# A change to a kernel

A Trainium2 kernel in raw Bass. Each change is traced through the code before it is run; then its result is given, and at the end why.

## The inputs

From the reference program:

~~~python
kernel_name = 'mk_adaln_d1_jaxref_r8_66064e'
_drawn_inputs = setup_inputs
def setup_inputs(seed: int=0):
    np.random.seed(seed)
    _w = jnp.asarray
    def _L0_attn_setup():
        import jax, jax.numpy as jnp
        import numpy as np
        H = 16
        def _split_heads(t):
            B, N, D = t.shape
            return t.reshape(B, N, H, D // H).transpose(0, 2, 1, 3)
        key = jax.random.key(seed)
        ks = jax.random.split(key, 9)
        B, N, D = (4, 512, 128)
        mk = lambda k, shape: jax.random.normal(k, shape, dtype=jnp.float32) * 0.02
        return {'x': jax.random.normal(ks[0], (B, N, D), dtype=jnp.float32), 'Wq': mk(ks[1], (D, D)), 'bq': mk(ks[2], (D,)), 'Wk': mk(ks[3], (D, D)), 'bk': mk(ks[4], (D,)), 'Wv': mk(ks[5], (D, D)), 'bv': mk(ks[6], (D,)), 'Wo': mk(ks[7], (D, D)), 'bo': mk(ks[8], (D,))}
    _L0_attn_in = _L0_attn_setup()
    def _L0_ffn_setup():
        import jax, jax.numpy as jnp
        import numpy as np
        D = 128
        E = 8
        K = 2
        DF = 512
        B, S = (2, 256)
        EPS_LN = 1e-05
        EPS_TOPK = 1e-08
        def _xavier(key, shape, fan_in, fan_out, dtype=jnp.float32):
            bound = float(np.sqrt(6.0 / (fan_in + fan_out)))
            return jax.random.uniform(key, shape, dtype, -bound, bound)
        key = jax.random.key(seed)
        kx, kg, k1, k2 = jax.random.split(key, 4)
        return {'x': jax.random.normal(kx, (B, S, D), jnp.float32), 'gamma': jnp.ones((D,), jnp.float32), 'beta': jnp.zeros((D,), jnp.float32), 'Wg': _xavier(kg, (E, D), D, E), 'bg': jnp.zeros((E,), jnp.float32), 'W1': _xavier(k1, (E, DF, D), D, DF), 'b1': jnp.zeros((E, DF), jnp.float32), 'W2': _xavier(k2, (E, D, DF), DF, D), 'b2': jnp.zeros((E, D), jnp.float32)}
    _L0_ffn_in = _L0_ffn_setup()
    _L0_c = _w((lambda *s: np.random.randn(*s).astype(np.float32) * 0.05)(8, 128))
    _L0_wmod = _w((lambda *s: np.random.randn(*s).astype(np.float32) * 0.05)(128, 6 * 128) * 128 ** (-0.5))
    _d = {'L0_attn_x': _L0_attn_in['x'], 'L0_attn_Wq': _L0_attn_in['Wq'], 'L0_attn_bq': _L0_attn_in['bq'], 'L0_attn_Wk': _L0_attn_in['Wk'], 'L0_attn_bk': _L0_attn_in['bk'], 'L0_attn_Wv': _L0_attn_in['Wv'], 'L0_attn_bv': _L0_attn_in['bv'], 'L0_attn_Wo': _L0_attn_in['Wo'], 'L0_attn_bo': _L0_attn_in['bo'], 'L0_ffn_gamma': _L0_ffn_in['gamma'], 'L0_ffn_beta': _L0_ffn_in['beta'], 'L0_ffn_Wg': _L0_ffn_in['Wg'], 'L0_ffn_bg': _L0_ffn_in['bg'], 'L0_ffn_W1': _L0_ffn_in['W1'], 'L0_ffn_b1': _L0_ffn_in['b1'], 'L0_ffn_W2': _L0_ffn_in['W2'], 'L0_ffn_b2': _L0_ffn_in['b2'], 'L0_c': _L0_c, 'L0_wmod': _L0_wmod}
    _x0 = _d['L0_attn_x']
    _d['L0_attn_x'] = jax.random.normal(jax.random.fold_in(jax.random.key(seed), 1), (8, 512, 128), dtype=_x0.dtype)
    del _x0
    return _d
def setup_inputs(seed=0):
    import zlib
    import numpy as np
    out = dict(_drawn_inputs(seed))
    spreads = {'L0_ffn_gamma': (1.0, 0.2),
     'L0_ffn_beta': (0.0, 0.307),
     'L0_ffn_bg': (0.0, 0.529),
     'L0_ffn_b1': (0.0, 0.526),
     'L0_ffn_b2': (0.0, 0.432)}
    factors = {'L0_attn_Wq': 8.0,
     'L0_attn_bq': 8.0,
     'L0_attn_Wv': 8.0,
     'L0_attn_bv': 8.0,
     'L0_attn_Wo': 8.0,
     'L0_attn_bo': 8.0}
    for name, (base, spread) in spreads.items():
        noise = np.random.default_rng([zlib.crc32(name.encode()), seed]).standard_normal(out[name].shape)
        drawn = base * np.exp(spread * noise) if base else spread * noise
        out[name] = jnp.asarray(drawn.astype(out[name].dtype))
    for name, factor in factors.items():
        out[name] = (out[name] * factor).astype(out[name].dtype)
    return out
~~~

## The kernel

This version passes the check below.

~~~python
from contextlib import ExitStack
import concourse.bass as bass
from concourse import mybir
F32 = mybir.dt.float32
F32R = mybir.dt.float32r
ACT = mybir.ActivationFunctionType
ALU = mybir.AluOpType
AX = mybir.AxisListType
P = 128
NB = 8
NJ = 4
TOK = P * NJ
G = 4
NG = NB // G
HEADS, DH = 16, 8
E = 8
CH = 4
NCH = E * CH
LAG = 3
RING = 4
LEAD = 6
STAGES = 30
STEPS = (NB - 1) * LEAD + STAGES
B_STEP = (NB - 1) * LEAD + 16
EARLY = 1
GATES_STEP = (G - 1) * LEAD + STAGES - 1
EPS_LN = 1e-5
EPS_TOPK = 1e-8
S_QK = (DH ** 0.5) ** (-0.25)
ds = bass.ds
def adaln_block(nc, x, wqv, wo, bqv, bo, gb, wg, bg, w12, b1, b2, c_t, wmod, mod_dram, w_dram, out):
    with ExitStack() as ctx:
        def sb(name, shape, dt=F32):
            return ctx.enter_context(nc.sbuf_tensor(name, shape, dt))
        names = {}
        def sem(name):
            names[name] = ctx.enter_context(nc.semaphore(name))
            return names[name]
        X = sb("X", [P, NB * TOK])
        WH = sb("WH", [P, 2 * E * 512], F32R)
        WL = sb("WL", [P, 2 * E * 512], F32R)
        XH = sb("XH", [P, NB * TOK], F32R)
        XL = sb("XL", [P, NB * TOK], F32R)
        ROWS = sb("ROWS", [P, NB, 5, P])
        HH = sb("HH", [P, RING, TOK], F32R)
        HL = sb("HL", [P, RING, TOK], F32R)
        STAGE = sb("STAGE", [P, 2, 512])
        WQV = sb("WQV", [P, 2, P])
        WO = sb("WO", [P, P])
        WG = sb("WG", [P, E])
        B1 = sb("B1", [P, NCH])
        B2 = sb("B2", [P, E])
        GB = sb("GB", [P, 2])
        BQV = sb("BQV", [64, 2, P], F32R)
        ONESR = sb("ONESR", [P, P], F32R)
        BG = sb("BG", [1, E])
        CT = sb("CT", [P, NB])
        SIL = sb("SIL", [P, 4, NB])
        MODT = sb("MODT", [P, 2, NB])
        IDENT = sb("IDENT", [P, P])
        HMASK = sb("HMASK", [P, HEADS, DH])
        NHALF = sb("NHALF", [P, NJ])
        RANK = sb("RANK", [P, E])
        ST = sb("ST", [P, 3, NB * NJ, 6])
        MV = sb("MV", [P, 3, NB * NJ, 2])
        VE = sb("VE", [P, 3, NB * NJ])
        RSTD = sb("RSTD", [P, 3, NB * NJ])
        NMR = sb("NMR", [P, 3, NB * NJ])
        SM = sb("SM", [P, 2, 3, HEADS * NJ])
        CTX = sb("CTX", [P, G, P])
        RDEN = sb("RDEN", [P, 2, G])
        MS = CTX
        GT = sb("GT", [P, 5, G * NJ, E])
        GS = sb("GS", [P, 8, G * NJ])
        WT = sb("WT", [P, P])
        ARENA = sb("ARENA", [P, 5 * G * TOK])
        def area(k):
            return ARENA[:, k * G * TOK:(k + 1) * G * TOK].rearrange("p (i n) -> p i n", i=G)
        XN, HT, V, EX, PR = (area(k) for k in range(5))
        WMOD = ARENA[:, 4 * G * TOK:4 * G * TOK + 6 * P]
        MOD8 = ARENA[0:NB, 4 * G * TOK + 6 * P:4 * G * TOK + 11 * P].rearrange("p (r n) -> p r n", r=5)
        MAG8 = ARENA[0:NB, 3 * G * TOK:3 * G * TOK + 6 * P].rearrange("p (k r n) -> p k r n", k=3, r=2)
        BRAW = ARENA[0:64, 3 * G * TOK + 6 * P:3 * G * TOK + 8 * P].rearrange("p (k n) -> p k n", k=2)
        BO = ARENA[0:NB, 3 * G * TOK + 8 * P:3 * G * TOK + 9 * P]
        ONES = ARENA[:, 3 * G * TOK + 9 * P:3 * G * TOK + 10 * P]
        HF = HT
        ACC, YW, YT, OT = (XN[:, k, :] for k in range(4))
        WB = ARENA[:, 3 * G * TOK:3 * G * TOK + E * TOK].rearrange("p (e n) -> p e n", e=E)
        bank = [ctx.enter_context(nc.psum_tensor(f"bank{k}", [P, 512], F32)) for k in range(8)]
        ld_x = [sem(f"ld_x{b}") for b in range(NB)]
        ld_mod, ld_qv, ld_small, ld_rows = sem("ld_mod"), sem("ld_qv"), sem("ld_small"), sem("ld_rows")
        ld_w = [sem("ld_w0"), sem("ld_w1")]
        s_const, s_pc, s_zero, s_es, s_sil, s_bqv, s_modp, s_modt, s_mod8p, s_mod8, s_dset, st_mod = (
            sem(n) for n in ("s_const", "s_pc", "s_zero", "s_es", "s_sil", "s_bqv", "s_modp", "s_modt", "s_mod8p",
                             "s_mod8", "s_dset", "st_mod"))
        (s_st, s_mv, s_ve, s_rstd) = ([sem(f"{n}{k}") for k in range(3)] for n in ("s_st", "s_mv", "s_ve", "s_rstd"))
        s_nmr = {k: sem(f"s_nmr{k}") for k in (0, 2)}
        (s_xn1, s_xg, s_xn1t, s_h1, s_q, s_v, s_mx, s_qs, s_vc, s_e, s_sm, s_rc, s_p, s_kx, s_pt, s_ptc, s_ctx, s_ct,
         s_m, s_ms, s_att, s_x1, s_xn2, s_t2, s_h2, s_xn3, s_xn3t, s_xf, s_xh, s_xl, s_lg, s_wt, s_wtc,
         s_r1, s_res) = (sem(n) for n in (
             "s_xn1", "s_xg", "s_xn1t", "s_h1", "s_q", "s_v", "s_mx", "s_qs", "s_vc", "s_e", "s_sm", "s_rc", "s_p",
             "s_kx", "s_pt", "s_ptc", "s_ctx", "s_ct", "s_m", "s_ms", "s_att", "s_x1", "s_xn2", "s_t2", "s_h2",
             "s_xn3", "s_xn3t", "s_xf", "s_xh", "s_xl", "s_lg", "s_wt", "s_wtc", "s_r1", "s_res"))
        s_qc, s_top, s_gz, s_gez, s_gate, s_w = sem("s_qc"), sem("s_top"), sem("s_gz"), sem("s_gez"), sem("s_gate"), sem("s_w")
        s_wh, s_wl = sem("s_wh"), sem("s_wl")
        st_w = [sem("st_w0"), sem("st_w1")]
        s_pre, s_gelu, s_hl, s_used, s_yread, s_acc, s_yt, s_ytt, s_o1, s_res2, st_out = (
            sem(n) for n in ("s_pre", "s_gelu", "s_hl", "s_used", "s_yread", "s_acc", "s_yt", "s_ytt", "s_o1",
                             "s_res2", "st_out"))
        ld_wb = [sem(f"ld_wb{e}") for e in range(E)]
        block = ctx.enter_context(nc.Block())
        x_p = x.rearrange("b (p j) d -> p b (j d)", j=NJ)
        out_p = out.rearrange("b (p j) d -> p b (j d)", j=NJ)
        heads = "p (m k) -> p m k"
        def tok(t, j):
            return t[:, j * P:(j + 1) * P]
        def per_token(t):
            return t.rearrange("p (j d) -> p j d", j=NJ)
        def at_step(t, engine_stages):
            for b in range(NB):
                stage = engine_stages.get(t - b * LEAD)
                if stage is not None:
                    stage(b)
        def first_statistics(t):
            return [t + 1] if t < NB - 1 else []
        def early_chunks(t):
            return range(EARLY * (t - B_STEP), EARLY * (t - B_STEP + 1)) if t >= B_STEP else range(0)
        LATE = EARLY * (STEPS - B_STEP)
        def weights_of_step(t):
            k = (t - 12) // 2
            return [k] if (t - 12) % 2 == 0 and 0 <= k < 2 * E else []
        def xs(b):
            return slice(b * TOK, (b + 1) * TOK)
        @block.sync
        def _(sp):
            sp.dma_start(CT[:], c_t).then_inc(ld_mod, 16)
            sp.dma_start(WMOD, wmod).then_inc(ld_mod, 16)
            for b in range(NB):
                sp.dma_start(X[:, b * TOK:(b + 1) * TOK], x_p[:, b, :]).then_inc(ld_x[b], 16)
            def weight_load(k):
                if k >= 2:
                    sp.wait_ge(s_wl, k - 1)
                sp.dma_start(STAGE[:, k % 2, :], w12[:, k * 512:(k + 1) * 512]).then_inc(ld_w[k % 2], 16)
            def gates_load(e):
                sp.dma_start(per_token(WB[:, e, :]), w_dram[0:1, :, e, :].to_broadcast([P, NJ, P])).then_inc(ld_wb[e], 16)
            weight_load(0)
            weight_load(1)
            sp.wait_ge(s_mod8, 1)
            sp.dma_start(mod_dram, MOD8[:]).then_inc(st_mod, 16)
            sp.wait_ge(st_mod, 16)
            sp.dma_start(ROWS[:], mod_dram.unsqueeze(0).to_broadcast([P, NB, 5, P])).then_inc(ld_rows, 16)
            for k in range(2, 2 * E):
                weight_load(k)
            sp.wait_ge(st_w[0], 16)
            sp.wait_ge(s_ct, NB)
            for e in range(E // 2):
                gates_load(e)
            sp.wait_ge(s_lg, NB)
            sp.wait_ge(s_xl, NB)
            for e in range(E // 2, E):
                gates_load(e)
            sp.wait_ge(st_w[1], 16)
            with sp.Fori(1, NB) as b:
                for e in range(E):
                    sp.wait_ge(s_yread, (b - 1) * E + e + 1)
                    sp.dma_start(per_token(WB[:, e, :]),
                                 w_dram[ds(b, 1), :, e, :].to_broadcast([P, NJ, P])).then_inc(ld_wb[e], 16)
                    if e == 3:
                        sp.wait_ge(s_res2, b)
                        sp.dma_start(out_p[:, ds(b - 1, 1), :], X[:, ds((b - 1) * TOK, TOK)]).then_inc(st_out, 16)
            sp.wait_ge(s_res2, NB)
            sp.dma_start(out_p[:, NB - 1, :], X[:, (NB - 1) * TOK:NB * TOK]).then_inc(st_out, 16)
            sp.wait_ge(st_out, 16 * NB)
        @block.gpsimd
        def _(pool):
            pl = nc.gpsimd
            pl.memset(IDENT[:], 0.0).then_inc(s_pc, 1)
            pl.memset(HMASK[:], S_QK * S_QK).then_inc(s_pc, 1)
            pl.memset(NHALF[:], -0.5).then_inc(s_pc, 1)
            pl.memset(ONES[:], 1.0).then_inc(s_const, 1)
            pool.wait_ge(s_pc, 3)
            pl.affine_select(out=IDENT[:], in_=IDENT[:], compare_op=ALU.not_equal, fill=1.0, base=0,
                             pattern=[[-1, P]], channel_multiplier=1).then_inc(s_const, 1)
            pl.affine_select(out=HMASK[:], in_=HMASK[:], compare_op=ALU.is_ge, fill=0.0, base=0,
                             pattern=[[-DH, HEADS], [0, DH]], channel_multiplier=1).then_inc(s_pc, 1)
            pool.wait_ge(s_pc, 4)
            pl.affine_select(out=HMASK[:], in_=HMASK[:], compare_op=ALU.is_ge, fill=0.0, base=DH - 1,
                             pattern=[[DH, HEADS], [0, DH]], channel_multiplier=-1).then_inc(s_const, 1)
            def rstd(k, b):
                at = slice(b * NJ, (b + 1) * NJ)
                pool.wait_ge(s_mv[k], b + 1)
                pl.tensor_scalar(VE[:, k, at], MV[:, k, at, 1], EPS_LN, None, ALU.add).then_inc(s_ve[k], 1)
                pool.wait_ge(s_ve[k], b + 1)
                pl.tensor_tensor(RSTD[:, k, at], VE[:, k, at], NHALF[:], ALU.pow).then_inc(s_rstd[k], 1)
            def weight_lo(k):
                pool.wait_ge(s_wh, k + 1)
                at = slice(k * 512, (k + 1) * 512)
                pl.tensor_tensor(WL[:, at], STAGE[:, k % 2, :], WH[:, at].bitcast(F32), ALU.subtract).then_inc(s_wl, 1)
            def first_norm(b):
                rstd(0, b)
            def add_bias(b):
                if b == 0:
                    pool.wait_ge(ld_rows, 16)
                xb = per_token(X[:, xs(b)])
                pool.wait_ge(s_xn1, b + 1)
                pl.tensor_tensor(xb, xb, ROWS[:, b:b + 1, 4, :].to_broadcast([P, NJ, P]), ALU.add).then_inc(s_xg, 1)
            def second_norm(b):
                rstd(1, b)
            def scale_norm(b):
                pool.wait_ge(s_xn2, b + 1)
                pl.tensor_tensor(per_token(V[:, b % G, :]), per_token(XN[:, b % G, :]),
                                 ROWS[:, b:b + 1, 2, :].to_broadcast([P, NJ, P]), ALU.mult).then_inc(s_t2, 1)
            def third_norm(b):
                rstd(2, b)
            def residual(b):
                h2 = per_token(V[:, b % G, :])
                pool.wait_ge(s_xn3, b + 1)
                pl.tensor_tensor(h2, h2, ROWS[:, b:b + 1, 3, :].to_broadcast([P, NJ, P]), ALU.mult).then_inc(s_r1, 1)
                pool.wait_ge(s_r1, b + 1)
                pl.tensor_tensor(X[:, xs(b)], X[:, xs(b)], V[:, b % G, :], ALU.add).then_inc(s_res, 1)
            stages = {10: add_bias, 17: second_norm, 19: scale_norm, 21: third_norm, 26: residual}
            first_norm(0)
            for t in range(STEPS):
                at_step(t, stages)
                for b in first_statistics(t):
                    first_norm(b)
                for k in weights_of_step(t):
                    weight_lo(k)
        @block.scalar
        def _(act):
            act.dma_start(WQV[:], wqv).then_inc(ld_qv, 16)
            act.wait_ge(s_zero, 1)
            for part in (0, 32):
                act.dma_start(BRAW[part:part + 1, :, :], bqv).then_inc(ld_qv, 16)
            act.wait_ge(ld_mod, 32)
            nc.scalar.activation(SIL[:, 0, :], CT[:], ACT.Exp, scale=-1.0).then_inc(s_es, 1)
            for dst, src in ((WO[:], wo), (WG[:], wg), (B1[:], b1), (B2[:], b2), (GB[:], gb),
                             (BO[:], bo.to_broadcast([NB, P])), (BG[:], bg)):
                act.dma_start(dst, src).then_inc(ld_small, 16)
            def norm(k, b, src, done):
                act.wait_ge(s_nmr[k], b + 1)
                for j in range(NJ):
                    a = b * NJ + j
                    last = nc.scalar.activation(tok(XN[:, b % G, :], j), tok(src, j), ACT.Identity,
                                                bias=NMR[:, k, a:a + 1], scale=RSTD[:, k, a:a + 1])
                last.then_inc(done, 1)
            def weight_hi(k):
                act.wait_ge(ld_w[k % 2], (k // 2 + 1) * 16)
                nc.scalar.activation(WH[:, k * 512:(k + 1) * 512], STAGE[:, k % 2, :], ACT.Copy).then_inc(s_wh, 1)
            def gates_store(g):
                act.wait_ge(s_wt, g + 1)
                if g > 0:
                    act.wait_ge(st_w[g - 1], 16)
                nc.scalar.activation(WT[:], bank[7][:, 0:P], ACT.Copy).then_inc(s_wtc, 1)
                act.wait_ge(s_wtc, g + 1)
                act.dma_start(w_dram[g * G:(g + 1) * G].rearrange("b j e p -> (b j e) p"), WT[:]).then_inc(st_w[g], 16)
            def first_norm(b):
                if b >= G:
                    act.wait_ge(s_xn3t, b - G + 1)
                norm(0, b, X[:, xs(b)], s_xn1)
            def modulate(b):
                if b == 0:
                    act.wait_ge(s_modt, 1)
                act.wait_ge(s_xn1t, b + 1)
                nc.scalar.activation(HT[:, b % G, :], bank[0][:], ACT.Identity, bias=MODT[:, 1, b:b + 1],
                                     scale=MODT[:, 0, b:b + 1]).then_inc(s_h1, 1)
            def exponentials(b):
                act.wait_ge(s_v, b + 1)
                if b >= G:
                    act.wait_ge(s_res, b - G + 1)
                nc.scalar.activation(V[:, b % G, :], bank[4][:], ACT.Copy).then_inc(s_vc, 1)
                act.wait_ge(s_qs, b + 1)
                nc.scalar.activation(EX[:, b % G, :], EX[:, b % G, :], ACT.Exp).then_inc(s_e, 1)
            def keys(b):
                act.wait_ge(s_p, b + 1)
                nc.scalar.activation(EX[:, b % G, :], PR[:, b % G, :], ACT.Exp, scale=S_QK).then_inc(s_kx, 1)
            def queries(b):
                act.wait_ge(s_pt, b + 1)
                nc.scalar.activation(HT[:, b % G, :], bank[3][:], ACT.Copy).then_inc(s_qc, 1)
                act.wait_ge(s_qc, b + 1)
                nc.scalar.activation(bank[3][:], bank[3][:], ACT.Exp, scale=S_QK,
                                     accum_out=RDEN[:, 0, b % G:b % G + 1]).then_inc(s_ptc, 1)
            def third_norm(b):
                norm(2, b, V[:, b % G, :], s_xn3)
            def experts_input(b):
                if b == 0:
                    act.wait_ge(ld_small, 112)
                act.wait_ge(s_xn3t, b + 1)
                nc.scalar.activation(PR[:, b % G, :], bank[7][:], ACT.Identity,
                                     bias=GB[:, 1:2], scale=GB[:, 0:1]).then_inc(s_xf, 1)
                act.wait_ge(s_xf, b + 1)
                nc.scalar.activation(XH[:, xs(b)], PR[:, b % G, :], ACT.Copy).then_inc(s_xh, 1)
            def gates_exp(g):
                act.wait_ge(s_gz, (g + 1) * G)
                nc.scalar.activation(GT[:, 1, :, :], GT[:, 0, :, :], ACT.Exp).then_inc(s_gez, 1)
            def gelus(b, chunks, first):
                for n in chunks:
                    slot = n % RING
                    done = b * NCH + n
                    act.wait_ge(s_pre, done + 1)
                    if not (first and n < RING):
                        act.wait_ge(s_used, done - RING + 1)
                    if first and n == 0:
                        act.wait_ge(s_att, NB)
                    nc.scalar.activation(HF[:, slot, :], bank[slot][:], ACT.Gelu, bias=B1[:, n:n + 1])
                    nc.scalar.activation(HH[:, slot, :], bank[slot][:], ACT.Gelu,
                                         bias=B1[:, n:n + 1]).then_inc(s_gelu, 1)
                    if first and n == LATE + 1:
                        gates_exp(NG - 1)
                    if first and n == LATE + 15:
                        gates_store(NG - 1)
            stages = {3: first_norm, 5: modulate, 8: exponentials, 10: keys, 11: queries, 24: third_norm,
                      26: experts_input}
            for t in range(STEPS):
                at_step(t, stages)
                if t == GATES_STEP:
                    gates_exp(0)
                if t == GATES_STEP + 7:
                    gates_store(0)
                for k in weights_of_step(t):
                    weight_hi(k)
                gelus(0, early_chunks(t), True)
            gelus(0, range(LATE, NCH), True)
            with act.Fori(1, NB) as b:
                gelus(b, range(NCH), False)
        @block.tensor
        def _(pe):
            mm = nc.tensor.matmul
            pe.wait_ge(ld_mod, 32)
            pe.wait_ge(s_sil, 1)
            for k, col in ((0, 1), (1, 0)):
                last = mm(bank[0][:, k * NB:(k + 1) * NB], WMOD[:, col * P:(col + 1) * P], SIL[:, 3, :],
                          start=True, stop=True)
            last.then_inc(s_modp, 1)
            mm(bank[2][0:NB, :], SIL[:, 3, :], WMOD[:, 2 * P:6 * P], start=True, stop=True).then_inc(s_mod8p, 1)
            pe.wait_ge(s_const, 3)
            pe.wait_ge(s_modt, 1)
            def transposes(dst, src):
                for j in range(NJ):
                    last = nc.tensor.transpose(tok(dst, j), tok(src, j), IDENT[:])
                return last
            def gates_transpose(g):
                pe.wait_ge(s_w, g + 1)
                pe.wait_ge(s_gz, G + 1 if g == 0 else NB)
                nc.tensor.transpose(bank[7][:, 0:P], GT[:, 4, :, :].rearrange("p a e -> p (a e)"),
                                    IDENT[:]).then_inc(s_wt, 1)
            def transpose_first_norm(b):
                pe.wait_ge(s_xn1, b + 1)
                if b > 0:
                    pe.wait_ge(s_h1, b)
                transposes(bank[0], XN[:, b % G, :]).then_inc(s_xn1t, 1)
            def project(b):
                if b == 0:
                    pe.wait_ge(s_mod8, 1)
                    pe.wait_ge(s_bqv, 2)
                    pe.wait_ge(ld_qv, 48)
                pe.wait_ge(s_h1, b + 1)
                for k, done, read in ((0, s_q, s_qs), (1, s_v, s_vc)):
                    acc = bank[2 + 2 * k]
                    if b > 0:
                        pe.wait_ge(read, b)
                    mm(acc[:], ONESR[0:64, :], BQV[:, k:k + 1, :].to_broadcast([64, NJ, P]),
                       start=True, stop=False, skip_group_check=True)
                    for j in range(NJ):
                        last = mm(tok(acc, j), tok(HT[:, b % G, :], j), WQV[:, k, :], start=False,
                                  stop=(j == NJ - 1), skip_group_check=True)
                    last.then_inc(done, 1)
            def transpose_softmax(b):
                pe.wait_ge(s_p, b + 1)
                if b > 0:
                    pe.wait_ge(s_ptc, b)
                transposes(bank[3], PR[:, b % G, :]).then_inc(s_pt, 1)
            def contexts(b):
                pe.wait_ge(s_kx, b + 1)
                pe.wait_ge(s_vc, b + 1)
                if b > 0:
                    pe.wait_ge(s_ct, b)
                for j in range(NJ):
                    last = mm(bank[1][:, 0:P], tok(V[:, b % G, :], j), tok(EX[:, b % G, :], j), start=(j == 0),
                              stop=(j == NJ - 1))
                last.then_inc(s_ctx, 1)
            def context_wo(b):
                if b == 0:
                    pe.wait_ge(ld_small, 112)
                pe.wait_ge(s_ct, b + 1)
                if b > 0:
                    pe.wait_ge(s_ms, b)
                mm(bank[5][:, 0:P], CTX[:, b % G, :], WO[:], start=True, stop=True).then_inc(s_m, 1)
            def attend(b):
                pe.wait_ge(s_ms, b + 1)
                pe.wait_ge(s_ptc, b + 1)
                if b > 0:
                    pe.wait_ge(s_x1, b)
                for j in range(NJ):
                    last = mm(tok(bank[6], j), tok(HT[:, b % G, :], j), MS[:, b % G, :], start=True, stop=True)
                last.then_inc(s_att, 1)
            def transpose_third_norm(b):
                pe.wait_ge(s_xn3, b + 1)
                if b > 0:
                    pe.wait_ge(s_gz, b)
                if b == G + 1:
                    pe.wait_ge(s_wtc, 1)
                transposes(bank[7], XN[:, b % G, :]).then_inc(s_xn3t, 1)
            def logits(b):
                pe.wait_ge(s_xf, b + 1)
                mm(bank[7][:, 0:NJ * E], ONESR[0:1, :].bitcast(F32), BG[:].unsqueeze(1).to_broadcast([1, NJ, E]),
                   start=True, stop=False, skip_group_check=True)
                for j in range(NJ):
                    last = mm(bank[7][:, j * E:(j + 1) * E], tok(PR[:, b % G, :], j), WG[:], start=False,
                              stop=(j == NJ - 1), skip_group_check=True)
                last.then_inc(s_lg, 1)
            def first_product(b, n, first):
                done = b * NCH + n
                e, c = n // CH, n % CH
                if first and n == 0:
                    pe.wait_ge(s_xl, 1)
                if first and c == 0:
                    pe.wait_ge(s_wl, 2 * (e + 1))
                if not (first and n < RING):
                    pe.wait_ge(s_gelu, done - RING + 1)
                w = slice(e * 1024 + c * P, e * 1024 + (c + 1) * P)
                at = ds(b * TOK, TOK)
                mm(bank[n % RING][:], WH[:, w], XH[:, at], start=True, stop=False)
                mm(bank[n % RING][:], WH[:, w], XL[:, at], start=False, stop=False)
                mm(bank[n % RING][:], WL[:, w], XH[:, at], start=False, stop=True).then_inc(s_pre, 1)
            def second_product(b, n, first):
                done = b * NCH + n
                e, c, slot = n // CH, n % CH, n % RING
                y = bank[4 + e % 2]
                if c == 0 and not (first and e < 2):
                    pe.wait_ge(s_yread, b * E + e - 1)
                w = slice(e * 1024 + 512 + c * P, e * 1024 + 512 + (c + 1) * P)
                pe.wait_ge(s_gelu, done + 1)
                mm(y[:], WH[:, w], HH[:, slot, :], start=(c == 0), stop=False)
                mm(y[:], WL[:, w], HH[:, slot, :], start=False, stop=False)
                pe.wait_ge(s_hl, done + 1)
                mm(y[:], WH[:, w], HL[:, slot, :], start=False, stop=(c == CH - 1)).then_inc(s_used, 1)
            def output_transposes(b):
                pe.wait_ge(s_yt, b + 1)
                transposes(bank[6], YT).then_inc(s_ytt, 1)
            def experts(b, chunks, first):
                for n in chunks:
                    first_product(b, n, first)
                    if n >= LAG:
                        second_product(b, n - LAG, first)
                    elif not first:
                        second_product(b - 1, n - LAG + NCH, False)
                    if n == 7 and not first:
                        output_transposes(b - 1)
                    if first and n == LATE + 13:
                        gates_transpose(NG - 1)
            stages = {4: transpose_first_norm, 6: project, 10: transpose_softmax, 11: contexts, 13: context_wo,
                      15: attend, 25: transpose_third_norm, 27: logits}
            for t in range(STEPS):
                at_step(t, stages)
                if t == GATES_STEP + 6:
                    gates_transpose(0)
                experts(0, early_chunks(t), True)
            experts(0, range(LATE, NCH), True)
            pe.wait_ge(s_xl, NB)
            with pe.Fori(1, NB) as b:
                experts(b, range(NCH), False)
            for n in range(NCH - LAG, NCH):
                second_product(NB - 1, n, False)
            output_transposes(NB - 1)
        @block.vector
        def _(dve):
            v = nc.vector
            v.memset(BRAW[:], 0.0).then_inc(s_zero, 1)
            for e in range(E):
                last = v.memset(RANK[:, e:e + 1], float(E - e))
            last.then_inc(s_dset, 1)
            dve.wait_ge(s_es, 1)
            dve.wait_ge(ld_mod, 32)
            v.tensor_scalar(SIL[:, 1, :], SIL[:, 0, :], 1.0, None, ALU.add).then_inc(s_dset, 1)
            dve.wait_ge(s_dset, 2)
            v.reciprocal(SIL[:, 2, :], SIL[:, 1, :]).then_inc(s_dset, 1)
            dve.wait_ge(s_dset, 3)
            v.tensor_tensor(SIL[:, 3, :], CT[:], SIL[:, 2, :], ALU.mult).then_inc(s_sil, 1)
            def stats(k, b, src):
                for j in range(NJ):
                    last = v.bn_stats(ST[:, k, b * NJ + j, :], tok(src, j))
                last.then_inc(s_st[k], 1)
                dve.wait_ge(s_st[k], b + 1)
                for j in range(NJ):
                    last = v.bn_aggr(MV[:, k, b * NJ + j, :], ST[:, k, b * NJ + j, :])
                last.then_inc(s_mv[k], 1)
            def shift(k, b):
                at = slice(b * NJ, (b + 1) * NJ)
                dve.wait_ge(s_rstd[k], b + 1)
                v.scalar_tensor_tensor(out=NMR[:, k, at], in0=MV[:, k, at, 0], scalar=-1.0, in1=RSTD[:, k, at],
                                       op0=ALU.mult, op1=ALU.mult).then_inc(s_nmr[k], 1)
            def modulation_columns():
                dve.wait_ge(s_modp, 1)
                v.tensor_scalar(MODT[:, 0, :], bank[0][:, 0:NB], 1.0, None, ALU.add)
                v.tensor_copy(MODT[:, 1, :], bank[0][:, NB:2 * NB]).then_inc(s_modt, 1)
            def bias_split():
                dve.wait_ge(ld_qv, 48)
                dve.wait_ge(s_const, 1)
                v.tensor_copy(ONESR[:], ONES[:]).then_inc(s_bqv, 1)
                v.tensor_copy(BQV[:], BRAW[:]).then_inc(s_dset, 1)
                dve.wait_ge(s_dset, 4)
                v.tensor_tensor(BQV[32:64, :, :], BRAW[32:64, :, :], BQV[32:64, :, :].bitcast(F32),
                                ALU.subtract).then_inc(s_bqv, 1)
            def modulation_rows():
                dve.wait_ge(s_mod8p, 1)
                v.tensor_copy(MOD8[:, 0:4, :], bank[2][0:NB, :].rearrange("p (r n) -> p r n", r=4)).then_inc(s_dset, 1)
                dve.wait_ge(s_dset, 5)
                g8 = MOD8[:, 0:4:3, :]
                v.scalar_tensor_tensor(out=MAG8[:, 0, :, :], in0=g8, scalar=-1.0, in1=g8, op0=ALU.mult,
                                       op1=ALU.max).then_inc(s_dset, 1)
                v.tensor_scalar(MAG8[:, 1, :, :], g8, 0.0, 2.0, ALU.is_ge, ALU.mult).then_inc(s_dset, 1)
                v.tensor_scalar(MOD8[:, 2, :], MOD8[:, 2, :], 1.0, None, ALU.add).then_inc(s_dset, 1)
                dve.wait_ge(s_dset, 8)
                v.tensor_scalar(MAG8[:, 2, :, :], MAG8[:, 0, :, :], 0.25, None, ALU.max).then_inc(s_dset, 1)
                dve.wait_ge(s_dset, 9)
                v.scalar_tensor_tensor(out=g8, in0=MAG8[:, 1, :, :], scalar=1.0, in1=MAG8[:, 2, :, :],
                                       op0=ALU.subtract, op1=ALU.mult).then_inc(s_dset, 1)
                dve.wait_ge(s_dset, 10)
                dve.wait_ge(ld_small, 112)
                v.tensor_tensor(MOD8[:, 4, :], MOD8[:, 0, :], BO[:], ALU.mult).then_inc(s_mod8, 1)
            z, ez, first_hot, eq, rest = (GT[:, k, :, :] for k in range(5))
            pr, second_hot, w = ez, eq, rest
            top, total, inv, best, rank1, second, rank2, scale = (GS[:, k, :] for k in range(8))
            linked = [0]
            def wide(t):
                return t.unsqueeze(2).to_broadcast([P, G * NJ, E])
            def link(ins):
                linked[0] += 1
                ins.then_inc(s_gate, 1)
                dve.wait_ge(s_gate, linked[0])
            def gates_shift(b):
                at = slice(b % G * NJ, (b % G + 1) * NJ)
                dve.wait_ge(s_lg, b + 1)
                part = bank[7][:, 0:NJ * E].rearrange("p (a e) -> p a e", e=E)
                v.tensor_reduce(top[:, at], part, AX.X, ALU.max).then_inc(s_top, 1)
                dve.wait_ge(s_top, b + 1)
                if b >= G:
                    dve.wait_ge(s_gez, 1)
                v.tensor_tensor(z[:, at, :], part, top[:, at].unsqueeze(2).to_broadcast([P, NJ, E]),
                                ALU.subtract).then_inc(s_gz, 1)
            def gates_softmax(g):
                dve.wait_ge(s_gez, g + 1)
                link(v.tensor_reduce(total, ez, AX.X, ALU.add))
                link(v.reciprocal(inv, total))
                link(v.tensor_tensor(pr, ez, wide(inv), ALU.mult))
            def gates_first(g):
                link(v.tensor_reduce(best, pr, AX.X, ALU.max))
                link(v.tensor_tensor(eq, pr, wide(best), ALU.is_equal))
                link(v.tensor_tensor(eq, eq, RANK[:].unsqueeze(1).to_broadcast([P, G * NJ, E]), ALU.mult))
                link(v.tensor_reduce(rank1, eq, AX.X, ALU.max))
                link(v.tensor_tensor(first_hot, eq, wide(rank1), ALU.is_equal))
            def gates_second(g):
                if g > 0:
                    dve.wait_ge(s_wt, g)
                link(v.scalar_tensor_tensor(out=rest, in0=first_hot, scalar=-2.0, in1=pr, op0=ALU.mult, op1=ALU.add))
                link(v.tensor_reduce(second, rest, AX.X, ALU.max))
                link(v.tensor_tensor(eq, rest, wide(second), ALU.is_equal))
                link(v.tensor_tensor(eq, eq, RANK[:].unsqueeze(1).to_broadcast([P, G * NJ, E]), ALU.mult))
                link(v.tensor_reduce(rank2, eq, AX.X, ALU.max))
                link(v.tensor_tensor(second_hot, eq, wide(rank2), ALU.is_equal))
            def gates_scale(g):
                link(v.tensor_tensor(first_hot, first_hot, second_hot, ALU.add))
                link(v.tensor_tensor(scale, best, second, ALU.add))
                link(v.tensor_scalar(scale, scale, EPS_TOPK, None, ALU.add))
                link(v.reciprocal(scale, scale))
                link(v.tensor_tensor(w, pr, first_hot, ALU.mult))
                v.tensor_tensor(w, w, wide(scale), ALU.mult).then_inc(s_w, 1)
            def first_stats(b):
                dve.wait_ge(ld_x[b], 16)
                stats(0, b, X[:, xs(b)])
            def first_shift(b):
                shift(0, b)
            def head_maxima(b):
                q = bank[2][:].rearrange(heads, k=DH)
                dve.wait_ge(s_q, b + 1)
                v.tensor_reduce(SM[:, b % 2, 0, :], q, AX.X, ALU.max).then_inc(s_mx, 1)
                dve.wait_ge(s_mx, b + 1)
                v.tensor_tensor(EX[:, b % G, :].rearrange(heads, k=DH), q,
                                SM[:, b % 2, 0, :].unsqueeze(2).to_broadcast([P, HEADS * NJ, DH]),
                                ALU.subtract).then_inc(s_qs, 1)
            def head_softmax(b):
                ex = EX[:, b % G, :].rearrange(heads, k=DH)
                dve.wait_ge(s_e, b + 1)
                v.tensor_reduce(SM[:, b % 2, 1, :], ex, AX.X, ALU.add).then_inc(s_sm, 1)
                dve.wait_ge(s_sm, b + 1)
                if b >= 2:
                    dve.wait_ge(s_p, b - 1)
                v.reciprocal(SM[:, b % 2, 2, :], SM[:, b % 2, 1, :]).then_inc(s_rc, 1)
                dve.wait_ge(s_rc, b + 1)
                if b == 0:
                    dve.wait_ge(s_mod8p, 1)
                    dve.wait_ge(st_mod, 16)
                if b >= G:
                    dve.wait_ge(s_lg, b - G + 1)
                    dve.wait_ge(s_xl, b - G + 1)
                v.tensor_tensor(PR[:, b % G, :].rearrange(heads, k=DH), ex,
                                SM[:, b % 2, 2, :].unsqueeze(2).to_broadcast([P, HEADS * NJ, DH]),
                                ALU.mult).then_inc(s_p, 1)
            def mask_context(b):
                dve.wait_ge(s_ctx, b + 1)
                v.tensor_tensor(CTX[:, b % G, :], bank[1][:, 0:P], HMASK[:].rearrange("p m k -> p (m k)"), ALU.mult)
                dve.wait_ge(s_ptc, b + 1)
                v.reciprocal(RDEN[:, 1, b % G:b % G + 1], RDEN[:, 0, b % G:b % G + 1]).then_inc(s_ct, 1)
            def scale_context(b):
                if b == 0:
                    dve.wait_ge(ld_rows, 16)
                dve.wait_ge(s_m, b + 1)
                v.scalar_tensor_tensor(out=MS[:, b % G, :], in0=bank[5][:, 0:P], scalar=RDEN[:, 1, b % G:b % G + 1],
                                       in1=ROWS[:, b, 0, :], op0=ALU.mult, op1=ALU.mult).then_inc(s_ms, 1)
            def add_attention(b):
                dve.wait_ge(s_att, b + 1)
                dve.wait_ge(s_xg, b + 1)
                v.tensor_tensor(X[:, xs(b)], bank[6][:], X[:, xs(b)], ALU.add).then_inc(s_x1, 1)
                dve.wait_ge(s_x1, b + 1)
                stats(1, b, X[:, xs(b)])
            def second_norm(b):
                dve.wait_ge(s_rstd[1], b + 1)
                for j in range(NJ):
                    a = b * NJ + j
                    last = v.tensor_scalar(tok(XN[:, b % G, :], j), tok(X[:, xs(b)], j), MV[:, 1, a, 0:1],
                                           RSTD[:, 1, a:a + 1], ALU.subtract, ALU.mult)
                last.then_inc(s_xn2, 1)
            def shift_norm(b):
                h2 = per_token(V[:, b % G, :])
                dve.wait_ge(s_t2, b + 1)
                v.tensor_tensor(h2, h2, ROWS[:, b:b + 1, 1, :].to_broadcast([P, NJ, P]), ALU.add).then_inc(s_h2, 1)
                dve.wait_ge(s_h2, b + 1)
                stats(2, b, V[:, b % G, :])
            def third_shift(b):
                shift(2, b)
            def input_lo(b):
                dve.wait_ge(s_xh, b + 1)
                v.tensor_tensor(XL[:, xs(b)], PR[:, b % G, :], XH[:, xs(b)].bitcast(F32), ALU.subtract).then_inc(s_xl, 1)
                gates_shift(b)
            def lo(b, n, first):
                slot = n % RING
                done = b * NCH + n
                dve.wait_ge(s_gelu, done + 1)
                if not (first and n < RING):
                    dve.wait_ge(s_used, done - RING + 1)
                v.tensor_tensor(HL[:, slot, :], HF[:, slot, :], HH[:, slot, :].bitcast(F32),
                                ALU.subtract).then_inc(s_hl, 1)
            def gated(b, e, first=False):
                done = b * E + e
                dve.wait_ge(s_used, done * CH + CH)
                dve.wait_ge(ld_wb[e], (b + 1) * 16)
                y = bank[4 + e % 2][:]
                if first and e in (0, 1, E - 1):
                    dve.wait_ge(s_xn3t, (G + e + 1) if e < 2 else NB)
                v.scalar_tensor_tensor(out=ACC if e == 0 else YW, in0=y, scalar=B2[:, e:e + 1], in1=WB[:, e, :],
                                       op0=ALU.add, op1=ALU.mult).then_inc(s_yread, 1)
                if e == 0:
                    return
                dve.wait_ge(s_yread, done + 1)
                if e > 1:
                    dve.wait_ge(s_acc, b * (E - 2) + e - 1)
                if e < E - 1:
                    v.tensor_tensor(ACC, ACC, YW, ALU.add).then_inc(s_acc, 1)
                else:
                    v.tensor_tensor(YT, ACC, YW, ALU.add).then_inc(s_yt, 1)
            def result(b):
                dve.wait_ge(s_ytt, b + 1)
                v.tensor_tensor(OT.rearrange("p (j d) -> p j d", j=NJ), bank[6][:].rearrange("p (j d) -> p j d", j=NJ),
                                ROWS[:, ds(b, 1), 3, :].to_broadcast([P, NJ, P]), ALU.mult).then_inc(s_o1, 1)
                dve.wait_ge(s_o1, b + 1)
                xr = X[:, ds(b * TOK, TOK)]
                v.tensor_tensor(xr, xr, OT, ALU.add).then_inc(s_res2, 1)
            def experts(b, chunks, first):
                for n in chunks:
                    lo(b, n, first)
                    if n % CH == 2 and n > CH:
                        gated(b, n // CH - 1, first)
                    if n == 2 and not first:
                        gated(b - 1, E - 1)
                    if n == 11 and not first:
                        result(b - 1)
                    if first and n == LATE + 4:
                        gates_softmax(NG - 1)
                    if first and n == LATE + 6:
                        gates_first(NG - 1)
                    if first and n == LATE + 8:
                        gates_second(NG - 1)
                    if first and n == LATE + 10:
                        gates_scale(NG - 1)
            stages = {2: first_shift, 7: head_maxima, 9: head_softmax, 12: mask_context,
                      14: scale_context, 16: add_attention, 18: second_norm, 20: shift_norm, 22: third_shift,
                      29: input_lo}
            gates_parts = (gates_softmax, gates_first, gates_second, gates_scale)
            first_stats(0)
            for t in range(STEPS):
                at_step(t, stages)
                for b in first_statistics(t):
                    first_stats(b)
                if t == 2:
                    modulation_columns()
                if t == 3:
                    bias_split()
                if t == 4:
                    modulation_rows()
                if 0 < t - GATES_STEP <= 4:
                    gates_parts[t - GATES_STEP - 1](0)
                experts(0, early_chunks(t), True)
            experts(0, range(LATE, NCH), True)
            dve.wait_ge(s_res, NB)
            with dve.Fori(1, NB) as b:
                experts(b, range(NCH), False)
            gated(NB - 1, E - 1)
            result(NB - 1)
def kernel(**inputs):
    import numpy as _np
    import concourse.bacc as _bacc
    from concourse.bass_utils import run_bass_kernel_spmd as _run
    a = {k: _np.asarray(v) for k, v in inputs.items()}
    d, e, f = P, E, CH * P
    w1 = a["L0_ffn_W1"].transpose(2, 0, 1)
    w2 = a["L0_ffn_W2"].transpose(0, 2, 1).reshape(e, CH, P, d).transpose(2, 0, 1, 3).reshape(P, e, CH * d)
    arrays = {
        "x": a["L0_attn_x"],
        "wqv": _np.stack([a["L0_attn_Wq"], a["L0_attn_Wv"]], axis=1), "wo": a["L0_attn_Wo"],
        "bqv": _np.stack([a["L0_attn_bq"], a["L0_attn_bv"]])[None], "bo": a["L0_attn_bo"].reshape(1, d),
        "gb": _np.stack([a["L0_ffn_gamma"], a["L0_ffn_beta"]], axis=1),
        "wg": a["L0_ffn_Wg"].T, "bg": a["L0_ffn_bg"].reshape(1, e),
        "w12": _np.stack([w1, w2], axis=2).reshape(P, 2 * e * f),
        "b1": a["L0_ffn_b1"].reshape(e * CH, P).T, "b2": a["L0_ffn_b2"].T,
        "c_t": a["L0_c"].T, "wmod": a["L0_wmod"],
    }
    arrays = {k: _np.ascontiguousarray(v) for k, v in arrays.items()}
    nc = _bacc.Bacc("TRN2", target_bir_lowering=False, num_devices=1)
    args = {k: nc.dram_tensor(k, v.shape, F32, kind="ExternalInput").ap() for k, v in arrays.items()}
    mod_dram = nc.dram_tensor("mod_dram", (NB, 5, P), F32).ap()
    w_dram = nc.dram_tensor("w_dram", (NB, NJ, E, P), F32).ap()
    out = nc.dram_tensor("out", (NB, TOK, P), F32, kind="ExternalOutput").ap()
    adaln_block(nc, mod_dram=mod_dram, w_dram=w_dram, out=out, **args)
    r = _run(nc, [arrays], core_ids=[0])
    return r.results[0]["out"]
~~~

## The check

Each version is built for the chip and then run in the instruction-level simulator with its race detector on. The run must end, and the outputs must be finite and agree with the reference within bounds. A version can fail by a data race, a semaphore race, a deadlock, NaN or inf, wrong values, a read of memory that it has not written, or a refusal by the build. The simulator fills memory that was never written with NaN and refuses most reads of bytes that still belong to an earlier tile.

## Change 1, to the kernel above

~~~diff
--- before.py
+++ after.py
@@ -19,7 +19,7 @@
 LAG = 3
 RING = 4
 LEAD = 6
-STAGES = 30
+STAGES = 27
 STEPS = (NB - 1) * LEAD + STAGES
 B_STEP = (NB - 1) * LEAD + 16
 EARLY = 1
@@ -96,10 +96,10 @@
         (s_st, s_mv, s_ve, s_rstd) = ([sem(f"{n}{k}") for k in range(3)] for n in ("s_st", "s_mv", "s_ve", "s_rstd"))
         s_nmr = {k: sem(f"s_nmr{k}") for k in (0, 2)}
         (s_xn1, s_xg, s_xn1t, s_h1, s_q, s_v, s_mx, s_qs, s_vc, s_e, s_sm, s_rc, s_p, s_kx, s_pt, s_ptc, s_ctx, s_ct,
-         s_m, s_ms, s_att, s_x1, s_xn2, s_t2, s_h2, s_xn3, s_xn3t, s_xf, s_xh, s_xl, s_lg, s_wt, s_wtc,
+         s_m, s_ms, s_att, s_x1, s_cen, s_h2, s_xn3, s_xn3t, s_xf, s_xh, s_xl, s_lg, s_wt, s_wtc,
          s_r1, s_res) = (sem(n) for n in (
              "s_xn1", "s_xg", "s_xn1t", "s_h1", "s_q", "s_v", "s_mx", "s_qs", "s_vc", "s_e", "s_sm", "s_rc", "s_p",
-             "s_kx", "s_pt", "s_ptc", "s_ctx", "s_ct", "s_m", "s_ms", "s_att", "s_x1", "s_xn2", "s_t2", "s_h2",
+             "s_kx", "s_pt", "s_ptc", "s_ctx", "s_ct", "s_m", "s_ms", "s_att", "s_x1", "s_cen", "s_h2",
              "s_xn3", "s_xn3t", "s_xf", "s_xh", "s_xl", "s_lg", "s_wt", "s_wtc", "s_r1", "s_res"))
         s_qc, s_top, s_gz, s_gez, s_gate, s_w = sem("s_qc"), sem("s_top"), sem("s_gz"), sem("s_gez"), sem("s_gate"), sem("s_w")
         s_wh, s_wl = sem("s_wh"), sem("s_wl")
@@ -127,8 +127,8 @@
             return range(EARLY * (t - B_STEP), EARLY * (t - B_STEP + 1)) if t >= B_STEP else range(0)
         LATE = EARLY * (STEPS - B_STEP)
         def weights_of_step(t):
-            k = (t - 12) // 2
-            return [k] if (t - 12) % 2 == 0 and 0 <= k < 2 * E else []
+            k = (t - 9) // 3
+            return [k] if (t - 9) % 3 == 0 and 0 <= k < 2 * E else []
         def xs(b):
             return slice(b * TOK, (b + 1) * TOK)
         @block.sync
@@ -206,10 +206,6 @@
                 pl.tensor_tensor(xb, xb, ROWS[:, b:b + 1, 4, :].to_broadcast([P, NJ, P]), ALU.add).then_inc(s_xg, 1)
             def second_norm(b):
                 rstd(1, b)
-            def scale_norm(b):
-                pool.wait_ge(s_xn2, b + 1)
-                pl.tensor_tensor(per_token(V[:, b % G, :]), per_token(XN[:, b % G, :]),
-                                 ROWS[:, b:b + 1, 2, :].to_broadcast([P, NJ, P]), ALU.mult).then_inc(s_t2, 1)
             def third_norm(b):
                 rstd(2, b)
             def residual(b):
@@ -218,7 +214,7 @@
                 pl.tensor_tensor(h2, h2, ROWS[:, b:b + 1, 3, :].to_broadcast([P, NJ, P]), ALU.mult).then_inc(s_r1, 1)
                 pool.wait_ge(s_r1, b + 1)
                 pl.tensor_tensor(X[:, xs(b)], X[:, xs(b)], V[:, b % G, :], ALU.add).then_inc(s_res, 1)
-            stages = {10: add_bias, 17: second_norm, 19: scale_norm, 21: third_norm, 26: residual}
+            stages = {10: add_bias, 17: second_norm, 19: third_norm, 24: residual}
             first_norm(0)
             for t in range(STEPS):
                 at_step(t, stages)
@@ -309,8 +305,8 @@
                         gates_exp(NG - 1)
                     if first and n == LATE + 15:
                         gates_store(NG - 1)
-            stages = {3: first_norm, 5: modulate, 8: exponentials, 10: keys, 11: queries, 24: third_norm,
-                      26: experts_input}
+            stages = {3: first_norm, 5: modulate, 8: exponentials, 10: keys, 11: queries, 22: third_norm,
+                      24: experts_input}
             for t in range(STEPS):
                 at_step(t, stages)
                 if t == GATES_STEP:
@@ -450,7 +446,7 @@
                     if first and n == LATE + 13:
                         gates_transpose(NG - 1)
             stages = {4: transpose_first_norm, 6: project, 10: transpose_softmax, 11: contexts, 13: context_wo,
-                      15: attend, 25: transpose_third_norm, 27: logits}
+                      15: attend, 23: transpose_third_norm, 25: logits}
             for t in range(STEPS):
                 at_step(t, stages)
                 if t == GATES_STEP + 6:
@@ -614,17 +610,21 @@
                 v.tensor_tensor(X[:, xs(b)], bank[6][:], X[:, xs(b)], ALU.add).then_inc(s_x1, 1)
                 dve.wait_ge(s_x1, b + 1)
                 stats(1, b, X[:, xs(b)])
+            def center(b):
+                dve.wait_ge(s_mv[1], b + 1)
+                for j in range(NJ):
+                    v.scalar_tensor_tensor(out=tok(V[:, b % G, :], j), in0=tok(X[:, xs(b)], j),
+                                           scalar=MV[:, 1, b * NJ + j, 0:1], in1=ROWS[:, b, 2, :],
+                                           op0=ALU.subtract, op1=ALU.mult).then_inc(s_cen, 1)
             def second_norm(b):
                 dve.wait_ge(s_rstd[1], b + 1)
+                dve.wait_ge(s_cen, (b + 1) * NJ)
                 for j in range(NJ):
                     a = b * NJ + j
-                    last = v.tensor_scalar(tok(XN[:, b % G, :], j), tok(X[:, xs(b)], j), MV[:, 1, a, 0:1],
-                                           RSTD[:, 1, a:a + 1], ALU.subtract, ALU.mult)
-                last.then_inc(s_xn2, 1)
-            def shift_norm(b):
-                h2 = per_token(V[:, b % G, :])
-                dve.wait_ge(s_t2, b + 1)
-                v.tensor_tensor(h2, h2, ROWS[:, b:b + 1, 1, :].to_broadcast([P, NJ, P]), ALU.add).then_inc(s_h2, 1)
+                    last = v.scalar_tensor_tensor(out=tok(V[:, b % G, :], j), in0=tok(V[:, b % G, :], j),
+                                                  scalar=RSTD[:, 1, a:a + 1], in1=ROWS[:, b, 1, :],
+                                                  op0=ALU.mult, op1=ALU.add)
+                last.then_inc(s_h2, 1)
                 dve.wait_ge(s_h2, b + 1)
                 stats(2, b, V[:, b % G, :])
             def third_shift(b):
@@ -684,8 +684,8 @@
                     if first and n == LATE + 10:
                         gates_scale(NG - 1)
             stages = {2: first_shift, 7: head_maxima, 9: head_softmax, 12: mask_context,
-                      14: scale_context, 16: add_attention, 18: second_norm, 20: shift_norm, 22: third_shift,
-                      29: input_lo}
+                      14: scale_context, 16: add_attention, 17: center, 18: second_norm, 20: third_shift,
+                      26: input_lo}
             gates_parts = (gates_softmax, gates_first, gates_second, gates_scale)
             first_stats(0)
             for t in range(STEPS):
~~~

### Trace

1. The hunks in diff order.
 - `STAGES` goes from 30 to 27. `STEPS`, `GATES_STEP` and `LATE` follow from it.
 - `s_xn2` and `s_t2` leave the semaphore list and `s_cen` enters, in both the targets and the names.
 - `weights_of_step` now uses start 9 and period 3, which touches STAGE, WH, WL, `s_wh` and `s_wl`.
 - Pool loses `scale_norm` (XN to V). Its stages become 17, 19 and 24.
 - ACT's `third_norm` and `experts_input` move to 22 and 24.
 - PE's `transpose_third_norm` and `logits` (bank 7) move to 23 and 25.
 - DVE gains `center` (X, MV, ROWS row 2 to V). `second_norm` now works in place on V with RSTD and ROWS row 1, and `shift_norm` goes.
 - DVE stages are now 17, 18, 20 and 26.

2. Constants. STEPS = 42 + 27 = 69 and B_STEP = 58. Early chunks run at t = 58..68, so n = 0..10 and LATE = 11. GATES_STEP = 18 + 26 = 44. The last stage is `input_lo(7)` at 42 + 26 = 68, inside `range(69)`. The late hooks fall at n = 12 (`gates_exp`), 15, 17, 19, 21 (DVE gates), 24 (transpose) and 26 (store). All lie between 11 and 31, so each runs exactly once.

3. Names. The tuple and the string list both lose `s_xn2, s_t2` and gain `s_cen` in the same place, before `s_h2`, so unpacking stays aligned. The remaining code has no `s_xn2` or `s_t2` wait: their only waiters were `scale_norm` and `shift_norm`, both removed.

4. Weights. k = 0 falls at t = 9, k = 1 at 12, k = 7 at 30 and k = 15 at 54. At t = 0, k = -3 is excluded, so all 16 run. `weight_hi(2)` at t = 15 needs `ld_w[0]` at 32. That load waits `s_wl` 1, from `weight_lo(0)` at t = 9, which needs `s_wh` 1 from the same step on ACT. Could SP block the loop? SP reaches load 2 after `s_mod8` (DVE t = 4) and the ROWS load, both independent of weights. Load 15 waits `s_wl` 14, from t = 48. SP then waits `st_w[0]` (ACT t = 51) and `s_ct` 8 (t = 54); neither needs anything that SP issues later. STAGE slot k%2 is reloaded only after `weight_lo(k-2)`, itself after `weight_hi(k-2)`. PE's first chunk at t = 58 waits `s_wl` 2 and is well behind. This closes.

5. Arithmetic and legality. `center` gives (X - mean) * row 2, where row 2 of MOD8 had 1.0 added. `second_norm` gives V * RSTD + row 1. The old path was ((X - mean) * rstd) * row 2 + row 1, so they are equal up to fp32 rounding. Operands are [P,128] fp32 slices with [P,1] fp32 scalars, all in SBUF and starting at partition 0. The Trainium skill's VectorE page warns of two SBUF inputs in different quadrants; these share one.

6. V hazards. Does `center(b)` overwrite V while PE still reads it? PE's `contexts(b)` reads V and increments `s_ctx`. DVE's `mask_context(b)` at stage 12 waits `s_ctx` b+1, ahead of stage 17 in DVE's queue. ACT's write of V is behind that too, since `contexts` waits `s_vc`. For b = 4 the old slot user is covered by `act.wait_ge(s_res, b - G + 1)`: residual(0) is at t = 24 and exponentials(4) at t = 32. Closed.

7. Same-engine reads. The VectorE page warns that DRAIN does not protect a read after write. `center` waits `s_mv[1]`, which covers the MV scalar; X is covered by `s_x1` in stage 16. All four center instructions increment `s_cen`, and `second_norm` waits `(b + 1) * NJ`: 4 for b = 0, 16 for b = 3, 32 for b = 7. Only one engine increments it, so the count has one meaning. RSTD is waited through `s_rstd[1]`. `stats(2)` waits `s_h2`, incremented on the last of four writes in VectorE's strict FIFO queue. ROWS was awaited in `scale_context(0)` at t = 14.

8. Handoff of V and X to others. ACT `third_norm` waits `s_nmr[2]`, incremented by DVE after `s_rstd[2]`, after Pool's `s_mv[2]`, after `s_h2`. Pool's `residual` waits `s_xn3` from ACT, so its in-place V write follows both DVE's statistics and ACT's read. Its X write follows `center`'s reads, because DVE waited `s_cen` before producing `s_h2`. Losing Pool's own earlier V write removes no needed order.

9. XN without DVE's write. `third_norm` now overwrites XN straight after the first norm's contents. Is PE's read finished? ACT's `modulate(b)` waited `s_xn1t` b+1 earlier in the ACT queue. For b = 4, `first_norm` at t = 27 waits `s_xn3t` 1, from t = 23. ACC and YW at t = 64 and 68 wait `s_xn3t` 5 and 6, from t = 47 and 53. Closed.

10. Same-step cycles. Tail order is DVE 16, DVE 17 with Pool 17, DVE 18, Pool 19, DVE 20, ACT 22, PE 23, ACT/Pool 24, PE 25, DVE 26. Each wait looks at an earlier stage; the two at 17 depend only on 16, and the two at 24 on 22 and 23. `head_softmax(4)` at t = 33 waits `s_xl` 1 from t = 26, on its own queue in that order.

11. Bank 7 and group 0 gates. `gates_shift(3)` and `gates_exp(0)` are at t = 44, and DVE gates at 45..48. `logits(4)` is at t = 49 and `gates_shift(4)` at 50. `gates_transpose(0)` at t = 50 waits `s_gz` 5, so those logits are read first. The store is at t = 51. `transpose_third_norm(5)` at t = 53 waits `s_wtc` 1. `logits(4)` precedes the transpose in PE order, and no other PE stage falls at t = 50. `gates_shift(4)` waits `s_gez` 1 from t = 44. No overlap appears.

12. Early experts. At t = 58 batch 7 is at stage 16; PE's `attend(7)` ran at 57 and waited `s_ms` 8 and `s_ptc` 8, releasing banks 0..5. `gelus` waits `s_att` 8 before writing HF over HT. `gated(0, 0)` at n = 6, t = 64, needs `s_used` 4 from `second_product(3)` in that PE step, and `ld_wb[0]` after `s_ct` 8 at t = 54. `gated(0, 1)` at n = 10, t = 68, needs `s_used` 8, from `second_product(7)` in that step. DVE's `input_lo(7)` precedes it in the queue. For group 1, `gates_exp` at n = 12 needs `s_gz` 8 from t = 68, the transpose at n = 24 follows `s_w` 2 from DVE n = 21, and the store is at n = 26. WB's upper half still waits `s_lg` and `s_xl` 8. No cycle.

13. Weighing. No fault stands. The riskiest new access is `center`'s write of V on DVE instead of Pool, and `dve.wait_ge(s_ctx, b + 1)` in `mask_context` closes it; the in-place follow-up is closed by `dve.wait_ge(s_cen, (b + 1) * NJ)`. What remains is a rounding change ahead of top-2 routing, with small odds of flipping a near tie. The forecast is a pass.

Verdict before the run: it passes the check (chance of passing: 93 in 100).

### Result

The version passed the check.

## Why change 1 passed

A near version failed with a data race:

~~~text
RaceCondition: Single-core race (core 0)
READ(MV) without proper synchronization with prior op WRITE(MV) which is DVE instruction #110, but this READ is only synchronized with DVE instructions through #109.
Prior Instruction I-2320 : DVE BNStatsAggregate wait:S[s_st1]>=1 out=[dt.float32@MV_set+64:[[192, 128], [1, 2]]] in=[dt.float32@ST_set+192:[[576, 128], [1, 6]]] 
[cut]
~~~

From that version to this one:

~~~diff
--- before.py
+++ after.py
@@ -612,4 +612,5 @@
                 stats(1, b, X[:, xs(b)])
             def center(b):
+                dve.wait_ge(s_mv[1], b + 1)
                 for j in range(NJ):
                     v.scalar_tensor_tensor(out=tok(V[:, b % G, :], j), in0=tok(X[:, xs(b)], j),
~~~

The easiest place to break was the mean that `center` takes as a scalar. `stats(1, b, ...)` ends with four `bn_aggr` writes of MV, the last carrying `.then_inc(s_mv[k], 1)`. `center(b)` is the next stage on the same engine and reads `MV[:, 1, b * NJ + j, 0:1]`. Before the change the mean was read in `second_norm`, behind `s_rstd[1]`, which Pool raises only after its own wait on `s_mv[1]`; `center` runs ahead of that chain.

`dve.wait_ge(s_mv[1], b + 1)` restores the order. The near version lacked only that line, and its message names READ(MV) against the `BNStatsAggregate` write, DVE instruction #110, with the read synchronized only through #109. The reading instruction is cut from the message; it is `center`, since the only other reader of `MV[:, 1, ...]` is Pool's `rstd`, behind its own `s_mv[1]` wait, and the one-line diff is in `center`.

The rule comes from the message, and the Trainium skill's VectorE page agrees: program order does not make a same-engine read after write safe, and a `[P,1]` statistic used as the next op's scalar was measured stale on trn2. The near version on a chip: not run.

The in-place pass over V is guarded likewise by `dve.wait_ge(s_cen, (b + 1) * NJ)`.

The trace in hindsight. The forecast was right. Step 7 decided it: it cites the VectorE page's warning and names the `s_mv[1]` wait as cover for the MV scalar, the line the near version lacked. Step 13 ranks the write of V as riskiest, though the near version's fault lay in the read of MV.

Step 10 is false in "Each wait looks at an earlier stage": `experts_input` and `residual` at 24 also wait inside their own stage, on `s_xf` and `s_r1`, which they raise themselves. These waits make no cycle, so the step's conclusion holds.

For the inputs checked, the pass shows that step 13's rounding change, with any flip of a near tie, stayed within the bounds.

To carry over. When a change moves a VectorE read of a fresh `[P,1]` statistic ahead of the cross-engine wait that used to cover it, check that a semaphore wait that covers the last write, or an explicit drain, still stands ahead of the read.
